# Gated linear attention with residual, then capacity-limited mixture-of-experts feed-forward

A Trainium2 kernel in raw Bass, and a series of changes to it. Each change is traced through the code, then its result is given.

The kernel normalises and projects the input, forms gates, runs attention, routes tokens and applies shared and expert feed-forward parts. The attention stage walks 32 tiles of 128 positions: three unrolled steps, seven loop trips of four steps, one last step and a `drain`. The Tensor engine (PE) fills the two PSUM banks of `ring` in numbered uses with decay logarithms, outputs and a per-batch state; the Scalar engine (ACT) empties them in the same order, and the semaphores `filled` and `emptied` count the uses. The Vector engine (DVE) weighs the decays in `weigh`, moves outputs from `psO` into the two `numc` buffers in `take`, and adds them to `g.xres` in `residual`. Pool prepares `kkw`, `vals` and `qsc` and scales `numc` in `normalise`; every hand-over between engines is a semaphore count.

## The inputs

The reference program's inputs, by name, type and shape:

~~~text
x: float32 [16, 256, 512]
ctx_2048: float32 [16, 256, 512]
g_xattn: float32 [1]
g_ffn: float32 [1]
L0_xattn_Wi: float32 [1536, 16]
L0_xattn_bi: float32 [16]
L0_xattn_Wf: float32 [1536, 16]
L0_xattn_bf: float32 [16]
L0_xattn_ln_scale: float32 [512]
L0_ffn_input_ids: int32 [4, 256]
L0_ffn_gate_w: float32 [16, 512]
L0_ffn_gate_b: float32 [16]
L0_ffn_W1: float32 [16, 352, 512]
L0_ffn_W3: float32 [16, 352, 512]
L0_ffn_W2: float32 [16, 512, 352]
L0_ffn_Ws1: float32 [352, 512]
L0_ffn_Ws3: float32 [352, 512]
L0_ffn_Ws2: float32 [512, 352]
~~~

## The kernel

This version passes the check below. Parts that the changes do not touch are left out, as marked.

~~~python
from contextlib import ExitStack
import numpy as np
import concourse.bass as bass
from concourse import mybir
F32 = mybir.dt.float32
F32R = mybir.dt.float32r
BF16 = mybir.dt.bfloat16
U32 = mybir.dt.uint32
ACT = mybir.ActivationFunctionType
ALU = mybir.AluOpType
AX = mybir.AxisListType
P = 128
B, S, D = 16, 256, 512
NH, DH = 16, 32
NT = B * S // P
DC = D // P
E, FI, CAP = 16, 352, 256
FC = -(-FI // P)
FLAST = FI - (FC - 1) * P
HB = B // 2
LN_EPS, CELL_EPS = 1e-5, 1e-6
SCALE = float(DH) ** -0.5
MASKED = -1e30
SMALL_E = 0.01
NOWHERE = 1.0e6
class Chain:
    def __init__(self, eng, sem):
        self.eng, self.sem, self.n, self.base = eng, sem, 0, 0
    def link(self, ins):
        self.n += 1
        ins.then_inc(self.sem, 1)
        self.eng.wait_ge(self.sem, self.base + self.n)
    def enter(self, i, per):
        self.static = self.n + self.base
        self.base, self.n, self.per = i * per + self.static, 0, per
    def leave(self, rounds):
        assert self.n == self.per, (self.n, self.per)
        self.base, self.n = 0, self.static + self.per * rounds
class Pools:
    def __init__(self, nc, ctx):
        self.nc, self.ctx = nc, ctx
    def sb(self, name, shape, dt=F32):
        return self.ctx.enter_context(self.nc.sbuf_tensor(name, shape, dt))
    def ps(self, name, shape, dt=F32):
        return self.ctx.enter_context(self.nc.psum_tensor(name, shape, dt))
    def sem(self, name):
        return self.ctx.enter_context(self.nc.semaphore(name))
def load_rows(eng, g, d, p, s):
    eng.dma_start(g.xres[:, bass.ds(4 * p, 4), :],
                  d.x[bass.ds(2 * p, 2)].rearrange("b (t p) d -> p (b t) d", p=P)).then_inc(g.x_in[s], 16)
def setup_stage(nc, g, d):
    with ExitStack() as ctx:
# ... lines 53 to 89 left out
        def _(act):
            for p in range(2):
                load_rows(act, g, d, p, p)
        @block.vector
        def _(dve):
            dve.wait_ge(loaded, 16 * 3)
            nc.vector.tensor_tensor(g.wc[:, :, :], wkv[:, 0, :, :], wkv[:, 1, :, :], ALU.add).then_inc(ch, 1)
def norm_project_stage(nc, g, d, first):
    tag = "g" if first else "r"
    PAIRS = B // 2
    with ExitStack() as ctx:
# ... lines 101 to 126 left out
        R0, LOOPS = 3, (PAIRS - 4) // 2
        def run(eng, step, drain, chain=None, per=0):
            for r in range(R0):
                step(0, r, False)
            with eng.Fori(0, LOOPS) as i:
                if chain:
                    chain.enter(i, per)
                for r in range(R0, R0 + 2):
                    step(i, r, False)
                if chain:
                    chain.leave(LOOPS)
            step(LOOPS, R0, True)
            drain(LOOPS, R0)
# ... lines 140 to 149 left out
            def load_x(p, s):
                load_rows(sp, g, d, p, s)
# ... lines 152 to 157 left out
            def refill(p, s):
                sp.wait_ge(var_ready, p + 1)
                load_x(p + 2, s)
# ... lines 161 to 211 left out
            def step(i, r, is_last):
                if not is_last:
                    measure(i, r + 1)
                norm(i, r)
# ... lines 216 to 218 left out
            def step(i, r, is_last):
                p, s = 2 * i + r, r % 2
                pool.wait_ge(var_ready, p + 1)
                if r >= 2:
                    pool.wait_ge(xn_ready, p - 1)
                nc.gpsimd.tensor_tensor(g.rs_stage[:, s, :], var[:, s, :], g.neghalf[:, 0:4], ALU.pow).then_inc(rs_ready, 1)
            run(pool, step, lambda i, r: None)
        @block.tensor
        def _(pe):
            def turn(i, r):
                p, s = 2 * i + r, r % 2
                pe.wait_ge(xn_ready, p + 1)
                for k in range(2):
                    if r >= 1:
                        pe.wait_ge(emptied, 2 * p + k - 1)
                    for c in range(DC):
                        for j in range(2):
# ... lines 236 to 238 left out
            def project(i, r):
                p, s = 2 * i + r, r % 2
                for k in range(2):
                    n = 2 * p + k
                    pe.wait_ge(xt_ready, n + 1)
                    if first and k == 0:
                        pe.wait_ge(c_in[s], 16 * i + 16 * (r // 2 + 1))
                    if r >= 1:
# ... lines 247 to 269 left out
            def step(i, r, is_last):
                turn(i, r)
                if r >= 1:
                    fold(i, r - 1)
                project(i, r)
            run(pe, step, fold)
        @block.scalar
        def _(act):
            def load_c(p, s):
                act.dma_start(cT[s][:, :, :, :],
                             d.ctxT[bass.ds(2 * p, 2)].rearrange("b (c p) t -> p b c t", p=P)).then_inc(c_in[s], 16)
            def copy(i, r):
                p = 2 * i + r
                for k in range(2):
# ... lines 284 to 288 left out
                    if first:
                        nc.scalar.activation(g.qT_all[:, bass.ds(n * DC, DC), :], psT[k][:, :, :],
                                             ACT.Copy).then_inc(emptied, 1)
            def sums(i, r):
                p = 2 * i + r
# ... lines 294 to 314 left out
            def step(i, r, is_last):
                if first and r >= 1 and not is_last:
                    load_c(2 * i + r + 1, (r + 1) % 2)
                copy(i, r)
                if r >= 1:
                    keep(i, r - 1)
                sums(i, r)
            run(act, step, keep)
def log1p_exp(nc, c, e, log_u, poly, mask):
    nc.vector.tensor_scalar(mask, e, SMALL_E, None, ALU.is_lt)
    c.link(nc.vector.tensor_scalar(poly, e, -0.25, 1.0 / 3.0, ALU.mult, ALU.add))
    c.link(nc.vector.tensor_tensor(poly, poly, e, ALU.mult))
    c.link(nc.vector.scalar_tensor_tensor(out=poly, in0=poly, scalar=0.5, in1=e, op0=ALU.subtract, op1=ALU.mult))
    c.link(nc.vector.scalar_tensor_tensor(out=poly, in0=poly, scalar=1.0, in1=e, op0=ALU.add, op1=ALU.mult))
    c.link(nc.vector.copy_predicated(log_u, mask.bitcast(U32), poly))
def gate_stage(nc, g, d):
    with ExitStack() as ctx:
# ... lines 332 to 335 left out
        F = a.sb("gF", [P, 2, S])
        am = a.sb("gam", [P, 2, 2, S])
        M = a.sb("gM", [P, 2, S])
# ... lines 339 to 342 left out
        psE = [a.ps(f"gpsE{k}", [P, 3, P]) for k in range(2)]
        chain, abs_ready, e_ready, exps_go, exps, ex_turned, saved = map(
            a.sem, ["gt_" + n for n in ("chain", "abs", "e", "exps_go", "exps", "ex_turned", "saved")])
        parts_ready, tanh_ready, part_made, rest_ready = map(a.sem, ("gt_parts", "gt_tanh", "gt_part_made", "gt_rest"))
        head_in = [a.sem(f"gt_head_in{k}") for k in range(2)]
        block = ctx.enter_context(nc.Block())
        @block.vector
        def _(dve):
            c = Chain(dve, chain)
            nc.vector.memset(ones[:, :], 1.0)
            dve.wait_ge(tanh_ready, 1)
            nc.vector.tensor_scalar(g.coef[:, :], g.coef[:, :], g.tanh[:, 0:1], None, ALU.mult)
            for k in range(2):
                dve.wait_ge(head_in[k], 16)
                last = nc.vector.tensor_scalar(f[:, k, :], head[:, k, 1, :], g.bias[:, 1:2], None, ALU.add)
            c.link(last)
            nc.vector.scalar_tensor_tensor(out=poly[:, :, :], in0=f[:, :, :], scalar=-1.0, in1=f[:, :, :], op0=ALU.mult,
# ... lines 360 to 364 left out
            for k in range(2):
                c.link(nc.vector.tensor_tensor_scan(F[:, k, :], ones[:, :], f[:, k, :], 0.0, ALU.mult, ALU.add))
                c.link(nc.vector.scalar_tensor_tensor(out=am[:, k, 0, :], in0=head[:, k, 0, :], scalar=g.bias[:, 0:1],
                                                      in1=F[:, k, :], op0=ALU.add, op1=ALU.subtract))
                c.link(nc.vector.tensor_tensor_scan(M[:, k, :], am[:, k, 0, :], am[:, k, 0, :], -3.0e38, ALU.max, ALU.max))
                nc.vector.tensor_scalar(am[:, k, 1, :], M[:, k, :], -1.0, None, ALU.mult)
                c.link(nc.vector.tensor_tensor(m[:, k, :], F[:, k, :], M[:, k, :], ALU.add))
                nc.vector.sem_inc(exps_go, 1)
                for q in range(3 if k == 1 else 0):
# ... lines 374 to 428 left out
def attention_stage(nc, g, d):
    with ExitStack() as ctx:
# ... lines 431 to 435 left out
        qsc = a.sb("qsc", [P, DC, P])
        kkw = a.sb("kkw", [P, NH, DH])
        vals = a.sb("vals", [P, 2, NH, DH])
        aml, amr = g.aml, g.amr
        dec = [a.sb(f"dec{c}", [P, 4, 4, P]) for c in range(2)]
        state = a.sb("state", [P, DC, 4, DH])
        back_w = a.sb("back_w", [P, 4, DH + 1])
        outT = a.sb("outT", [P, DC, P])
        numc = [a.sb(f"numc{c}", [P, NH, DH]) for c in range(2)]
        sq = a.sb("sq", [P, NH, DH])
        sm = a.sb("sm", [P, 2, 5, NH])
        psQ = a.ps("psQ", [P, 4, 512])
        ring = [a.ps(f"ring{k}", [P, 512]) for k in range(2)]
        psO = a.ps("psO", [P, 2, 512])
        (filled, emptied, v_ready, qk_done, c_done, inter_done, back_done, sq_ready, o_taken, red_done, ve_ready,
         t_ready, kk_ready, qsc_ready, state_zero, weights_set, chain, pch) = map(
            a.sem, ["at_" + n for n in (
                "filled", "emptied", "v_ready", "qk_done", "c_done", "inter_done", "back_done", "sq_ready", "o_taken",
                "red_done", "ve_ready", "t_ready", "kk_ready", "qsc_ready", "state_zero", "weights_set", "chain",
                "pool")])
        ctx_in = [a.sem(f"at_ctx_in{u}") for u in range(2)]
        em_in = a.sem("at_em_in")
        kT_in = [a.sem(f"at_kT_in{u}") for u in range(2)]
        q_in = [a.sem(f"at_q_in{u}") for u in range(2)]
        am_in = [a.sem(f"at_am_in{c}") for c in range(2)]
        block = ctx.enter_context(nc.Block())
        R0, RPL, LOOPS = 3, 4, 7
        assert R0 + RPL * LOOPS + 1 == NT
        USES = 22
        FIRST = (2, 7, 12, 18, 23, 29, 34)
        LAST2, OUT, STATE = 0, 2, 3
        def next2(r):
            return 4 - r % 2 if r > 0 else 3
        def bank(r, j):
            return ring[(FIRST[r] + j) % 2]
        def uses(i, r, j):
            return USES * i + FIRST[r] + j
        def state_use(i, r):
            return uses(i, r, STATE if r > 0 else STATE - 1)
        def run(eng, chain_obj, per, step, drain):
            for r in range(R0):
                step(0, r, False)
            with eng.Fori(0, LOOPS) as i:
                if chain_obj:
                    chain_obj.enter(i, per)
                for r in range(R0, R0 + RPL):
                    step(i, r, False)
                if chain_obj:
                    chain_obj.leave(LOOPS)
            step(LOOPS, R0, True)
            drain(LOOPS, R0)
        def batch(i, r):
            return 2 * i + r // 2
        @block.sync
        def _(sp):
            def load_keys(b, u):
                sp.dma_start(kT[u][:, :, :], d.ctxT[bass.ds(b, 1)].rearrange("b (c p) t -> p (b c) t", p=P)).then_inc(kT_in[u], 16)
                sp.dma_start(qst[u][:, :, :], g.qT_all[:, bass.ds(b * DC, DC), :]).then_inc(q_in[u], 16)
            def load_ctx(b, u):
                sp.dma_start(ctxs[u][:, :, :], d.ctx[bass.ds(b, 1)].rearrange("b (c p) d -> p (b c) d", p=P)).then_inc(ctx_in[u], 16)
# ... lines 496 to 505 left out
            def decays_done(n):
                i, r = (0, n) if n < R0 else divmod(n - R0, RPL)
                return uses(i, r if n < R0 else r + R0, LAST2 + 1) + 1
            load_decay(0, 0)
            load_keys(0, 0)
# ... lines 511 to 514 left out
            for b in range(1, B):
                if b >= 2:
                    sp.wait_ge(qk_done, 2 * b - 2)
                    sp.wait_ge(qsc_ready, b - 1)
                load_keys(b, b % 2)
                sp.wait_ge(filled, decays_done(2 * b - 2))
                load_decay(b, 0)
                sp.wait_ge(qsc_ready, b)
                load_em(b)
                if b + 1 < B:
                    sp.wait_ge(v_ready, 2 * b)
                    sp.wait_ge(kk_ready, b)
                    load_ctx(b + 1, (b + 1) % 2)
                sp.wait_ge(filled, decays_done(2 * b - 1))
                load_decay(b, 1)
        @block.tensor
        def _(pe):
            def ring_free(use):
                pe.wait_ge(emptied, use - 1)
            def decay(i, r, k, out):
                c = r % 2
                if k == 0:
                    pe.wait_ge(am_in[c], 64 * i + 32 * (r // 2 + 1))
                for gg in range(4):
                    h = 4 * gg + k
                    nc.tensor.matmul(out[:, gg * P:(gg + 1) * P], aml[32 * c:32 * c + 6, h, :], amr[32 * c:32 * c + 6, h, :],
                                     start=(gg == 0), stop=(gg == 3), skip_group_check=True)
                nc.tensor.matmul(out[:, :], g.identb[:, :], g.causal[:, :, :].rearrange("p a t -> p (a t)"), start=False,
                                 stop=True, skip_group_check=True).then_inc(filled, 1)
            def queries(i, r):
                n, u, c = 4 * i + r, (r // 2) % 2, r % 2
# ... lines 546 to 554 left out
                last.then_inc(qk_done, 1)
            def values(i, r, out):
                b, c = batch(i, r), r % 2
                if c == 1:
                    pe.wait_ge(qsc_ready, b + 1)
                    for gg in range(4):
                        last = nc.tensor.matmul(out[:, gg * P:(gg + 1) * P], state[:, gg, :, :].rearrange("p h d -> p (h d)"),
                                                qsc[:, gg, :], start=(gg == 0), stop=False, skip_group_check=True)
                    last.then_inc(inter_done, 1)
                pe.wait_ge(v_ready, 2 * b + c + 1)
                for gg in range(4):
                    for k in range(4):
                        last = nc.tensor.matmul(out[32 * k:32 * k + 32, gg * P:(gg + 1) * P], vals[:, c, 4 * gg + k, :],
                                                dec[c][:, k, gg, :], start=(c == 0 and gg == 0), stop=True,
                                                skip_group_check=True)
                last.then_inc(filled, 1)
            def gather_state(i, r, out):
                b = batch(i, r)
                pe.wait_ge(kk_ready, b + 1)
                pe.wait_ge(v_ready, 2 * b + 1)
                for gg in range(4):
                    for k in range(4):
                        h = 4 * gg + k
                        last = nc.tensor.matmul(out[32 * k:32 * k + 32, gg * DH:(gg + 1) * DH], kkw[:, h, :],
                                                vals[:, 0, h, :], start=True, stop=True)
                last.then_inc(filled, 1)
            def back(i, r, out_use):
                n = 4 * i + r
                pe.wait_ge(emptied, out_use + 1)
                if r >= 1:
                    pe.wait_ge(o_taken, n)
                for gg in range(4):
                    at = (gg % 2) * 132
                    last = nc.tensor.matmul(psO[:, gg // 2, at:at + 132], outT[:, gg, :],
                                            back_w[:, :, :].rearrange("p k e -> p (k e)"), start=True, stop=True)
                last.then_inc(back_done, 1)
            def step(i, r, is_last):
                use = lambda j: uses(i, r, j)
                queries(i, r)
                for k in range(2):
                    ring_free(use(LAST2 + k))
                    decay(i, r, 2 + k, bank(r, LAST2 + k))
                if r >= 1:
                    ring_free(use(OUT))
                    values(i, r - 1, bank(r, OUT))
                if r % 2 == 0:
                    j = STATE if r > 0 else STATE - 1
                    ring_free(use(j))
                    gather_state(i, r, bank(r, j))
                if not is_last:
                    ring_free(use(next2(r)))
                    decay(i, r + 1, 0, bank(r, next2(r)))
                if r >= 1:
                    back(i, r - 1, use(OUT))
                if not is_last:
                    ring_free(use(next2(r) + 1))
                    decay(i, r + 1, 1, bank(r, next2(r) + 1))
            def drain(i, r):
                pe.wait_ge(c_done, 4 * NT)
                ring_free(uses(i, r, OUT + 1))
                values(i, r, bank(r, OUT + 1))
                back(i, r, uses(i, r, OUT + 1))
            for k in range(2):
                decay(0, 0, k, ring[k])
            pe.wait_ge(weights_set, 1)
            run(pe, None, 0, step, drain)
        @block.scalar
        def _(act):
            def exps(r, k, use, src):
                act.wait_ge(filled, use + 1)
                nc.scalar.activation(dec[r % 2][:, k, :, :].rearrange("p a t -> p (a t)"), src[:, :],
                                     ACT.Exp).then_inc(emptied, 1)
            def keep_output(use, src):
                act.wait_ge(filled, use + 1)
                nc.scalar.activation(outT[:, :, :].rearrange("p c t -> p (c t)"), src[:, :], ACT.Copy).then_inc(emptied, 1)
            def keep_state(use, src):
                act.wait_ge(filled, use + 1)
                for k in range(4):
                    last = nc.scalar.activation(state[32 * k:32 * k + 32, :, k, :],
                                                src[32 * k:32 * k + 32, 0:DC * DH].rearrange("p (g e) -> p g e", e=DH),
                                                ACT.Copy, scale=SCALE)
                last.then_inc(emptied, 1)
            def square(i, r):
                n = 4 * i + r
                act.wait_ge(back_done, n + 1)
                if r >= 1:
                    act.wait_ge(red_done, n)
                o = psO[:, :, 0:264].rearrange("p a (h e) -> p a h e", e=DH + 1)[:, :, :, 0:DH]
                nc.scalar.activation(sq[:, :, :].rearrange("p (a h) d -> p a h d", a=2), o, ACT.Square).then_inc(sq_ready, 1)
            def step(i, r, is_last):
                use = lambda j: uses(i, r, j)
                for k in range(2):
                    exps(r, 2 + k, use(LAST2 + k), bank(r, LAST2 + k))
                if r >= 1:
                    keep_output(use(OUT), bank(r, OUT))
                if r % 2 == 0:
                    j = STATE if r > 0 else STATE - 1
                    keep_state(use(j), bank(r, j))
                if not is_last:
                    for k in range(2):
                        exps(r + 1, k, use(next2(r) + k), bank(r, next2(r) + k))
                if r >= 1:
                    square(i, r - 1)
            def drain(i, r):
                keep_output(uses(i, r, OUT + 1), bank(r, OUT + 1))
                square(i, r)
            for k in range(2):
                exps(0, k, k, ring[k])
            act.wait_ge(state_zero, 1)
            run(act, None, 0, step, drain)
        @block.vector
        def _(dve):
            c_ = Chain(dve, chain)
            def tm(kind, i, r):
                return g.tmE[:, kind, bass.ds(batch(i, r) * NH, NH)].rearrange("p (a h) -> p a h", a=2)
            def weigh(i, r, k, use):
                n, c = 4 * i + r, r % 2
                dve.wait_ge(emptied, use + 1)
                if k == 0:
                    dve.wait_ge(qk_done, n + 1)
                dk = dec[c][:, k, :, :].rearrange("p a t -> p (a t)")
                nc.vector.scalar_tensor_tensor(out=dk, in0=psQ[:, k, :], scalar=SCALE, in1=dk,
                                               op0=ALU.mult, op1=ALU.mult).then_inc(c_done, 1)
            def take(i, r):
                n, c = 4 * i + r, r % 2
                v = sm[:, r % 2]
                dve.wait_ge(sq_ready, n + 1)
                o = psO[:, :, 0:264].rearrange("p a (h e) -> p a h e", e=DH + 1)
                total = o[:, :, :, DH]
                half = lambda k: v[:, k, :].rearrange("p (a h) -> p a h", a=2)
                nc.vector.tensor_tensor(numc[c][:, :, :].rearrange("p (a h) d -> p a h d", a=2), o[:, :, :, 0:DH],
                                        g.coef[:, :].rearrange("p (a h d) -> p a h d", a=2, d=DH), ALU.mult)
                c_.link(nc.vector.scalar_tensor_tensor(out=half(0), in0=total, scalar=-1.0, in1=tm(1 + c, i, r),
                                                       op0=ALU.mult, op1=ALU.max))
                c_.link(nc.vector.tensor_tensor(half(1), total, half(0), ALU.max))
                nc.vector.sem_inc(o_taken, 1)
                c_.link(nc.vector.tensor_scalar(v[:, 1, :], v[:, 1, :], CELL_EPS, None, ALU.add))
                nc.vector.scalar_tensor_tensor(out=v[:, 2, :], in0=v[:, 1, :], scalar=CELL_EPS, in1=v[:, 1, :],
                                               op0=ALU.mult, op1=ALU.mult)
                c_.link(nc.vector.tensor_reduce(v[:, 3, :], sq[:, :, :], AX.X, ALU.add))
                nc.vector.sem_inc(red_done, 1)
                nc.vector.scalar_tensor_tensor(out=v[:, 4, :], in0=v[:, 3, :], scalar=1.0 / DH, in1=v[:, 2, :],
                                               op0=ALU.mult, op1=ALU.add).then_inc(ve_ready, 1)
            def residual(i, r):
                n = 4 * i + r
                dve.wait_ge(t_ready, n + 1)
                x = g.xres[:, bass.ds(n, 1), :].rearrange("p a d -> p (a d)")
                nc.vector.tensor_tensor(x, x, numc[r % 2][:, :, :].rearrange("p h d -> p (h d)"), ALU.add)
            nc.vector.memset(state[:, :, :, :], 0.0).then_inc(state_zero, 1)
            def decay_use(i, r, k):
                if k >= 2:
                    return uses(i, r, LAST2 + k - 2)
                return uses(i, r - 1, next2(r - 1) + k) if r > 0 else k
            def step(i, r, is_last):
                for k in range(4):
                    weigh(i, r, k, decay_use(i, r, k))
                if r >= 2:
                    residual(i, r - 2)
                if r >= 1:
                    take(i, r - 1)
            def drain(i, r):
                residual(i, r - 1)
                take(i, r)
                residual(i, r)
            run(dve, c_, 4 * 4, step, drain)
        @block.gpsimd
        def _(pool):
            c_ = Chain(pool, pch)
            c_.link(nc.gpsimd.memset(back_w[:, :, :], -1.0 / DH))
            for pattern, base, sign, compare, fill in (
                    ([[-DH, 4], [-1, DH + 1]], 0, 1, ALU.not_equal, 1.0 - 1.0 / DH),
                    ([[-DH, 4], [0, DH + 1]], 0, 1, ALU.is_ge, 0.0),
                    ([[DH, 4], [0, DH + 1]], DH - 2, -1, ALU.is_ge, 0.0)):
                c_.link(nc.gpsimd.affine_select(out=back_w[:, :, :], in_=back_w[:, :, :], compare_op=compare, fill=fill,
                                                base=base, pattern=pattern, channel_multiplier=sign))
            c_.link(nc.gpsimd.memset(back_w[:, :, DH:DH + 1], 0.0))
            nc.gpsimd.affine_select(out=back_w[:, :, DH:DH + 1], in_=back_w[:, :, DH:DH + 1], compare_op=ALU.not_equal,
                                    fill=1.0, base=1 - DH, pattern=[[-DH, 4], [0, 1]],
                                    channel_multiplier=1).then_inc(weights_set, 1)
            c_.link(nc.gpsimd.memset(vals[:, :, :, DH - 1:DH], 1.0))
            def keys(i, r):
                b, u = batch(i, r), (r // 2) % 2
                pool.wait_ge(ctx_in[u], 16 * i + 16 * (r // 4 + 1))
                if r >= 2:
                    pool.wait_ge(emptied, state_use(i, r - 2) + 1)
                kw = g.tmE[:, 0, bass.ds(b * NH, NH)].rearrange("p (h o) -> p h o", o=1).broadcast_to([P, NH, DH])
                nc.gpsimd.tensor_tensor(kkw[:, :, :], ctxs[u][:, 0, :].rearrange("p (h d) -> p h d", d=DH), kw,
                                        ALU.mult).then_inc(kk_ready, 1)
            def lift_values(i, r, c):
                b, u = batch(i, r), (r // 2) % 2
                v = ctxs[u][:, c, :].rearrange("p (h d) -> p h d", d=DH)
                nc.gpsimd.tensor_tensor(vals[:, c, :, 0:DH - 1], v[:, :, 0:DH - 1],
                                        v[:, :, DH - 1:DH].broadcast_to([P, NH, DH - 1]), ALU.subtract).then_inc(v_ready, 1)
            def scale_queries(i, r):
                b, u = batch(i, r), (r // 2) % 2
                pool.wait_ge(q_in[u], 16 * i + 16 * (r // 4 + 1))
                pool.wait_ge(em_in, 128 * i + 64 * (r // 2 + 1))
                if r >= 2:
                    pool.wait_ge(inter_done, b)
                nc.gpsimd.tensor_tensor(qsc[:, :, :], qst[u][:, :, P:S], emb[:, :, :], ALU.mult).then_inc(qsc_ready, 1)
            def normalise(i, r):
                n = 4 * i + r
                v = sm[:, r % 2]
                pool.wait_ge(ve_ready, n + 1)
                c_.link(nc.gpsimd.tensor_tensor(v[:, 4, :], v[:, 4, :], g.neghalf[:, 0:NH], ALU.pow))
                nc.gpsimd.tensor_tensor(numc[r % 2][:, :, :], numc[r % 2][:, :, :],
                                        v[:, 4, :].rearrange("p (h o) -> p h o", o=1).broadcast_to([P, NH, DH]),
                                        ALU.mult).then_inc(t_ready, 1)
            keys(0, 0)
            lift_values(0, 0, 0)
            def step(i, r, is_last):
                if r >= 1:
                    normalise(i, r - 1)
                if r % 2 == 0:
                    lift_values(i, r, 1)
                    scale_queries(i, r)
                elif not is_last:
                    keys(i, r + 1)
                    lift_values(i, r + 1, 0)
            run(pool, c_, 4, step, normalise)
def routing_stage(nc, g, d):
    with ExitStack() as ctx:
        a = Pools(nc, ctx)
        ab, e, lu, mask, sp, score, sel, tmp, pos = [a.sb("rt_" + n, [P, NT, E]) for n in
                                                     ("ab", "e", "lu", "mask", "sp", "score", "sel", "tmp", "pos")]
        oh = a.sb("rt_oh", [P, 2, NT, E])
        chosen = a.sb("rt_chosen", [P, NT, E], BF16)
        tot, keep, upto = [a.sb("rt_" + n, [P, E, NT]) for n in ("tot", "keep", "upto")]
        top = a.sb("rt_top", [P, NT, 8])
        topi = a.sb("rt_topi", [P, NT, 8], U32)
        idx, gk, pk, ok, slot = [a.sb("rt_" + n, [P, 2, NT]) for n in ("idx", "gk", "pk", "ok", "slot")]
        den = a.sb("rt_den", [P, NT])
        ps_before = a.ps("rt_before", [P, NT, E])
        ps_total = a.ps("rt_total", [P, NT, E])
        chain, abs_ready, e_ready, sp_ready, score_ready, chosen_ready, counted = map(
            a.sem, ["rt_" + n for n in ("chain", "abs", "e_ready", "sp_ready", "score_ready", "chosen_ready", "counted")])
        w_high, gk_ready, pool_chain = a.sem("rt_w_high"), a.sem("rt_gk"), a.sem("rt_pool")
        picked = a.sb("rt_picked", [P, 2, NT, E])
# ... lines 793 to 797 left out
        def _(pool):
# ... lines 799 to 806 left out
            while n > 1:
                c.link(nc.gpsimd.tensor_tensor(picked[:, :, :, 0:n], picked[:, :, :, 0:n], picked[:, :, :, n:2 * n], ALU.add))
                n //= 2
            nc.gpsimd.tensor_tensor(gk[:, :, :], picked[:, :, :, 0], picked[:, :, :, 1], ALU.add).then_inc(gk_ready, 1)
        @block.vector
        def _(dve):
            c = Chain(dve, chain)
            l = g.logits[:, :, :]
            nc.vector.scalar_tensor_tensor(out=ab[:, :, :], in0=l, scalar=-1.0, in1=l, op0=ALU.mult,
# ... lines 816 to 818 left out
            nc.vector.scalar_tensor_tensor(out=sp[:, :, :], in0=l, scalar=0.0, in1=lu[:, :, :], op0=ALU.max,
                                           op1=ALU.add).then_inc(sp_ready, 1)
            dve.wait_ge(score_ready, 1)
            bias = g.gate_b[:, :].rearrange("p (o e) -> p o e", o=1).broadcast_to([P, NT, E])
            c.link(nc.vector.tensor_tensor(sel[:, :, :], score[:, :, :], bias, ALU.add))
            for t in range(NT):
                last = nc.vector.max(top[:, t, :], sel[:, t, :])
# ... lines 826 to 830 left out
            for k in range(2):
                c.link(nc.vector.tensor_copy(idx[:, k, :], topi[:, :, k]))
                mine = idx[:, k, :].rearrange("p (t o) -> p t o", o=1).broadcast_to([P, NT, E])
                c.link(nc.vector.tensor_tensor(oh[:, k, :, :], ids, mine, ALU.is_equal))
            nc.vector.tensor_tensor(chosen[:, :, :], oh[:, 0, :, :], oh[:, 1, :, :], ALU.add).then_inc(chosen_ready, 1)
            c.link(nc.vector.memset(keep[:, :, :], 1.0))
            c.link(nc.vector.memset(keep[:, :, 0:1], 0.0))
            dve.wait_ge(counted, 1)
            c.link(nc.vector.tensor_copy(tot[:, :, :], ps_total[:, :, :].rearrange("p t e -> p e t")))
            flat = lambda x: x[:, :, :].rearrange("p e t -> p (e t)")
            c.link(nc.vector.tensor_tensor_scan(flat(upto), flat(keep), flat(tot), 0.0, ALU.mult, ALU.add))
            c.link(nc.vector.tensor_tensor(upto[:, :, :], upto[:, :, :], tot[:, :, :], ALU.subtract))
            c.link(nc.vector.tensor_tensor(pos[:, :, :], upto[:, :, :].rearrange("p e t -> p t e"), ps_before[:, :, :], ALU.add))
            for k in range(2):
                c.link(nc.vector.tensor_tensor(tmp[:, :, :], pos[:, :, :], oh[:, k, :, :], ALU.mult))
                c.link(nc.vector.tensor_reduce(pk[:, k, :], tmp[:, :, :], AX.X, ALU.add))
            c.link(nc.vector.tensor_scalar(ok[:, :, :], pk[:, :, :], float(CAP), None, ALU.is_lt))
            dve.wait_ge(gk_ready, 1)
            c.link(nc.vector.tensor_tensor(den[:, :], gk[:, 0, :], gk[:, 1, :], ALU.add))
            c.link(nc.vector.reciprocal(den[:, :], den[:, :]))
            c.link(nc.vector.tensor_tensor(gk[:, :, :], gk[:, :, :],
# ... lines 852 to 854 left out
            c.link(nc.vector.scalar_tensor_tensor(out=slot[:, :, :], in0=idx[:, :, :], scalar=float(CAP), in1=pk[:, :, :],
                                                  op0=ALU.mult, op1=ALU.add))
            c.link(nc.vector.tensor_scalar(ok[:, :, :], ok[:, :, :], -NOWHERE, NOWHERE, ALU.mult, ALU.add))
            c.link(nc.vector.tensor_tensor(slot[:, :, :], slot[:, :, :], ok[:, :, :], ALU.add))
            c.link(nc.vector.tensor_copy(g.slot[:, :, :], slot[:, :, :]))
        @block.scalar
# ... lines 861 to 877 left out
def load13(sp, g, d, expert, c):
    src = (d.ws13T[c * P:(c + 1) * P, :] if expert is None else
           d.w13T[bass.ds(expert, 1), c * P:(c + 1) * P, :].rearrange("e p n -> p (e n)"))
    sp.dma_start(g.raw13[:, c, :], src).then_inc(g.w_in[c], 16)
# ... lines 882 to 890 left out
def load_weights(sp, g, d, expert):
    for c in range(DC):
        load13(sp, g, d, expert, c)
    load2(sp, g, d, expert)
# ... lines 895 to 911 left out
def ffn_part(nc, g, d, b, a, kind, prev):
    shared, sending, collecting = kind != "experts", kind == "send", kind == "collect"
    COUNT = HB if shared else E
    FIRST = HB if collecting else 0
# ... lines 916 to 921 left out
    BEFORE = {"send": 0, "experts": 16, "collect": 16 * (E + 1)}[kind]
# ... lines 923 to 926 left out
    names += ["sent_ready", "hold"] if sending else []
    names += ["idx_ready", "hold", "chain", "done"] if collecting else []
    s = {n: a.sem(f"{tag}_{n}") for n in names}
    x_in = None if shared else [a.sem(f"{tag}_x_in{k}") for k in range(2)]
# ... lines 931 to 938 left out
    R0, LOOPS = 3, (COUNT - 4) // 2
    def run(eng, step, chain=None, per=0):
        for r in range(R0):
            step(0, r, False)
        with eng.Fori(0, LOOPS) as i:
            if chain:
                chain.enter(i, per)
            for r in range(R0, R0 + 2):
                step(i, r, False)
            if chain:
                chain.leave(LOOPS)
        step(LOOPS, R0, True)
    def split13_high(i, r):
# ... lines 952 to 959 left out
    END = (LOOPS, R0 + 1)
# ... lines 961 to 966 left out
        def next2(q):
            sp.wait_ge(s["wh2"], 2 * q)
            sp.wait_ge(s["wl2"], 2 * q)
            load2(sp, g, d, q)
        def split_done(per, high, low):
            sp.wait_ge(s[high], per * (1 if shared else COUNT))
            sp.wait_ge(s[low], per * (1 if shared else COUNT))
# ... lines 974 to 990 left out
                def step(i, r, is_last):
                    q = 2 * i + r
                    if r >= 2:
                        leave(q + (FIRST - 2), 1, 2 * q - 1)
                    leave(q, 0, 2 * q if r >= 2 else q + 1)
# ... lines 996 to 1030 left out
    def tensor(pe, finish):
# ... lines 1032 to 1046 left out
        def hidden(i, r, m):
# ... lines 1048 to 1067 left out
            last.then_inc(s["h_done"], 1)
        def back(i, r):
            q = 2 * i + r
            w, h = w2[wslot(r)], hs[r % 2]
            pe.wait_ge(s["hl_ready"], 3 * q + 3)
            if collecting:
                pe.wait_ge(s["wl2"], 2)
                pe.wait_ge(s["wh2"], 2)
            elif not sending:
                pe.wait_ge(s["wl2"], 2 * q + 2)
                pe.wait_ge(s["wh2"], 2 * q + 2)
            for j in range(2):
                if r >= 1:
                    pe.wait_ge(s["y_taken" if shared else "y_staged"], 2 * q - 1 + j)
                elif prev:
                    pe.wait_ge(prev.s["y_taken" if prev.shared else "y_staged"], 2 * prev.COUNT - 1 + j)
                for k in range(FC):
                    n = rows[k]
                    for p, (hp, wp) in enumerate(((0, 0), (0, 1), (1, 0))):
                        last = nc.tensor.matmul(psY[j][:, :], h[hp][0:n, k, j * P:(j + 1) * P], w[wp][0:n, k, :],
                                                start=(k == 0 and p == 0), stop=(k == FC - 1 and p == 2))
                last.then_inc(s["y_done"], 1)
# ... lines 1090 to 1094 left out
        def step(i, r, is_last):
            hidden(i, r, 0)
            hidden(i, r, 1)
            if not is_last:
                turn(i, r + 1)
            hidden(i, r, 2)
            if r >= 1:
                back(i, r - 1)
# ... lines 1103 to 1138 left out
        def step(i, r, is_last):
            if not shared and r == 0:
                act.wait_ge(prev.s["h_done"], 3 * prev.COUNT)
                split13_high(i, 1)
            silu(i, r, 0)
            silu(i, r, 1)
            high(i, r, 0)
            if sending and is_last:
                part.after.split13_high(0, 0)
            if not is_last:
                split_x(i, r + 1)
            if not shared and r >= 1 and not is_last:
                split13_high(i, r + 1)
            silu(i, r, 2)
            high(i, r, 1)
            high(i, r, 2)
            if not shared or collecting and r == 0 and not is_last:
                split2(i, r)
            if not shared and r >= 1:
                stage(i, r - 1)
        run(act, step)
        return (lambda: None) if shared else (lambda: stage(END[0], END[1] - 1))
    def vector(dve, finish):
        ch = Chain(dve, s["chain"]) if collecting else None
        row = lambda t: g.xres[:, bass.ds(t, 1), :].rearrange("p a n -> p (a n)")
        def normed(out, t):
            return nc.vector.tensor_scalar(out, row(t), g.mu_all[:, bass.ds(t, 1)], g.rs_all[:, bass.ds(t, 1)],
                                           ALU.subtract, ALU.mult)
# ... lines 1167 to 1189 left out
        def gated(i, r, m):
# ... lines 1191 to 1196 left out
            nc.vector.tensor_tensor(hh[0:n, m, :], sg[0:n, m, :], psH[m][0:n, 1, :], ALU.mult).then_inc(s["hh_done"], 1)
        def add(i, r):
            q = 2 * i + r
            for j in range(2):
                dve.wait_ge(s["y_done"], 2 * q + j + 1)
                x = row(2 * q + (2 * FIRST + j))
                nc.vector.scalar_tensor_tensor(out=x, in0=psY[j][:, :], scalar=g.tanh[:, 1:2], in1=x, op0=ALU.mult,
                                               op1=ALU.add).then_inc(s["y_taken"], 1)
        def send(i, r, k):
            q = 2 * i + r
# ... lines 1207 to 1211 left out
        def index(b, k):
            nc.vector.tensor_copy(gidx[k][:, :, :], g.slot[:, :, bass.ds(2 * b, 2)]).then_inc(s["idx_ready"], 1)
# ... lines 1214 to 1233 left out
        def step(i, r, is_last):
            q = 2 * i + r
            if shared and not is_last:
                fetch(i, r + 1)
            if collecting and r >= 2:
                dve.wait_ge(s["y_taken"], 2 * q - 2)
                collect(q + (FIRST - 2), 1, q - 1)
                index(q + (FIRST - 1), 1)
            if not shared and r == 0:
                for c in range(DC):
                    split13_rest(i, 1, c)
            if sending:
                send(i, r, 0)
                send(i, r, 1)
            gated(i, r, 0)
            if sending:
                send(i, r, 2)
                send(i, r, 3)
            gated(i, r, 1)
            if sending and is_last:
                for c in range(DC):
                    part.after.split13_rest(0, 0, c)
            if not is_last:
                split_x(i, r + 1)
            if not shared and r >= 1 and not is_last:
                for c in range(DC):
                    split13_rest(i, r + 1, c)
            if r == 0:
                gated(i, r, 2)
            if collecting:
                collect(q, 0, q + 1)
                index(q + FIRST if is_last else q + 1, 0)
            if r >= 1:
                gated(i, r, 2)
            if not shared or collecting and r == 0 and not is_last:
                split2(i, r)
            if shared and r >= 1:
                add(i, r - 1)
        def drain():
            i, r = END
            q = 2 * i + r
            if shared:
                add(i, r - 1)
            if collecting:
                dve.wait_ge(s["y_taken"], 2 * q)
                collect(q + (FIRST - 2), 1, q - 1)
                collect(q + (FIRST - 1), 0, q + 1)
# ... lines 1281 to 1312 left out
        def step(i, r, is_last):
            q = 2 * i + r
            for m in range(FC):
                if sending and m < 2:
                    scatter(i, r, 2 * m)
                    scatter(i, r, 2 * m + 1)
                rest(i, r, m)
                if collecting and r >= 2 and m == 0:
                    gather(1, 2 * q + 1)
            if collecting:
                gather(0, 2 * q + 2 if r >= 2 else q + 3)
# ... lines 1324 to 1347 left out
        def _(sp):
            for part in parts:
                part.sync(sp, None)
        @block.tensor
        def _(pe):
            finish = lambda: None
            for part in parts:
                finish = part.tensor(pe, finish)
            finish()
# ... lines 1357 to 1424 left out
def kernel(**inputs):
# ... lines 1426 to 1444 left out
    ins = {name: nc.dram_tensor(name, a.shape, _mybir.dt.from_np(a.dtype), kind="ExternalInput").ap()
# ... lines 1446 to 1456 left out
def program(nc, ins):
    out = nc.dram_tensor("out", (B, S, D), F32, kind="ExternalOutput").ap()
    gt = nc.dram_tensor("gates", (2, B, NH, S), F32, kind="Internal").ap()
    am = nc.dram_tensor("am", (2, 3, B, NH, S), BF16, kind="Internal").ap()
    em = nc.dram_tensor("em", (B, NH, P), F32, kind="Internal").ap()
    disp = nc.dram_tensor("disp", (E * CAP, D), F32, kind="Internal").ap()
    yexp = nc.dram_tensor("yexp", (E * CAP, D), F32, kind="Internal").ap()
    build(nc, Dram(ins, out, gt, am, em, disp, yexp))
~~~

## The check

Each version is built for the chip and then run in the instruction-level simulator with its race detector on. The run must end, and the outputs must be finite and agree with the reference within bounds. A version can fail by a data race (a PSUM bank conflict among them), a semaphore race, a deadlock, NaN or inf, wrong values, a read of memory that it has not written, or a refusal by the build. The simulator fills memory that was never written with NaN and refuses most reads of bytes that still belong to an earlier tile.

## Change 1, to the kernel above

~~~diff
--- before.py
+++ after.py
@@ -448,10 +448,10 @@
         ring = [a.ps(f"ring{k}", [P, 512]) for k in range(2)]
         psO = a.ps("psO", [P, 2, 512])
         (filled, emptied, v_ready, qk_done, c_done, inter_done, back_done, sq_ready, o_taken, red_done, ve_ready,
-         t_ready, kk_ready, qsc_ready, state_zero, weights_set, chain, pch) = map(
+         x_done, t_ready, kk_ready, qsc_ready, state_zero, weights_set, chain, pch) = map(
             a.sem, ["at_" + n for n in (
                 "filled", "emptied", "v_ready", "qk_done", "c_done", "inter_done", "back_done", "sq_ready", "o_taken",
-                "red_done", "ve_ready", "t_ready", "kk_ready", "qsc_ready", "state_zero", "weights_set", "chain",
+                "red_done", "ve_ready", "x_done", "t_ready", "kk_ready", "qsc_ready", "state_zero", "weights_set", "chain",
                 "pool")])
         ctx_in = [a.sem(f"at_ctx_in{u}") for u in range(2)]
         em_in = a.sem("at_em_in")
@@ -462,16 +462,14 @@
         R0, RPL, LOOPS = 3, 4, 7
         assert R0 + RPL * LOOPS + 1 == NT
         USES = 22
-        FIRST = (2, 7, 12, 18, 23, 29, 34)
+        FIRST = (2, 6, 12, 17, 23, 28, 34)
         LAST2, OUT, STATE = 0, 2, 3
         def next2(r):
-            return 4 - r % 2 if r > 0 else 3
+            return 3 + r % 2 if r > 0 else 2
         def bank(r, j):
             return ring[(FIRST[r] + j) % 2]
         def uses(i, r, j):
             return USES * i + FIRST[r] + j
-        def state_use(i, r):
-            return uses(i, r, STATE if r > 0 else STATE - 1)
         def run(eng, chain_obj, per, step, drain):
             for r in range(R0):
                 step(0, r, False)
@@ -597,10 +595,9 @@
                 if r >= 1:
                     ring_free(use(OUT))
                     values(i, r - 1, bank(r, OUT))
-                if r % 2 == 0:
-                    j = STATE if r > 0 else STATE - 1
-                    ring_free(use(j))
-                    gather_state(i, r, bank(r, j))
+                if r % 2 == 1:
+                    ring_free(use(STATE))
+                    gather_state(i, r, bank(r, STATE))
                 if not is_last:
                     ring_free(use(next2(r)))
                     decay(i, r + 1, 0, bank(r, next2(r)))
@@ -611,9 +608,9 @@
                     decay(i, r + 1, 1, bank(r, next2(r) + 1))
             def drain(i, r):
                 pe.wait_ge(c_done, 4 * NT)
-                ring_free(uses(i, r, OUT + 1))
-                values(i, r, bank(r, OUT + 1))
-                back(i, r, uses(i, r, OUT + 1))
+                pe.wait_ge(emptied, uses(i, r, STATE) + 1)
+                values(i, r, bank(r, STATE + 1))
+                back(i, r, uses(i, r, STATE + 1))
             for k in range(2):
                 decay(0, 0, k, ring[k])
             pe.wait_ge(weights_set, 1)
@@ -647,9 +644,8 @@
                     exps(r, 2 + k, use(LAST2 + k), bank(r, LAST2 + k))
                 if r >= 1:
                     keep_output(use(OUT), bank(r, OUT))
-                if r % 2 == 0:
-                    j = STATE if r > 0 else STATE - 1
-                    keep_state(use(j), bank(r, j))
+                if r % 2 == 1:
+                    keep_state(use(STATE), bank(r, STATE))
                 if not is_last:
                     for k in range(2):
                         exps(r + 1, k, use(next2(r) + k), bank(r, next2(r) + k))
@@ -679,6 +675,8 @@
                 n, c = 4 * i + r, r % 2
                 v = sm[:, r % 2]
                 dve.wait_ge(sq_ready, n + 1)
+                if r >= 2:
+                    dve.wait_ge(x_done, n - 1)
                 o = psO[:, :, 0:264].rearrange("p a (h e) -> p a h e", e=DH + 1)
                 total = o[:, :, :, DH]
                 half = lambda k: v[:, k, :].rearrange("p (a h) -> p a h", a=2)
@@ -699,7 +697,8 @@
                 n = 4 * i + r
                 dve.wait_ge(t_ready, n + 1)
                 x = g.xres[:, bass.ds(n, 1), :].rearrange("p a d -> p (a d)")
-                nc.vector.tensor_tensor(x, x, numc[r % 2][:, :, :].rearrange("p h d -> p (h d)"), ALU.add)
+                nc.vector.tensor_tensor(x, x, numc[r % 2][:, :, :].rearrange("p h d -> p (h d)"),
+                                        ALU.add).then_inc(x_done, 1)
             nc.vector.memset(state[:, :, :, :], 0.0).then_inc(state_zero, 1)
             def decay_use(i, r, k):
                 if k >= 2:
@@ -736,13 +735,15 @@
                 b, u = batch(i, r), (r // 2) % 2
                 pool.wait_ge(ctx_in[u], 16 * i + 16 * (r // 4 + 1))
                 if r >= 2:
-                    pool.wait_ge(emptied, state_use(i, r - 2) + 1)
+                    pool.wait_ge(filled, uses(i, r - 1, STATE) + 1)
                 kw = g.tmE[:, 0, bass.ds(b * NH, NH)].rearrange("p (h o) -> p h o", o=1).broadcast_to([P, NH, DH])
                 nc.gpsimd.tensor_tensor(kkw[:, :, :], ctxs[u][:, 0, :].rearrange("p (h d) -> p h d", d=DH), kw,
                                         ALU.mult).then_inc(kk_ready, 1)
             def lift_values(i, r, c):
                 b, u = batch(i, r), (r // 2) % 2
                 v = ctxs[u][:, c, :].rearrange("p (h d) -> p h d", d=DH)
+                if c == 1 and r >= 2:
+                    pool.wait_ge(filled, uses(i, r, OUT) + 1)
                 nc.gpsimd.tensor_tensor(vals[:, c, :, 0:DH - 1], v[:, :, 0:DH - 1],
                                         v[:, :, DH - 1:DH].broadcast_to([P, NH, DH - 1]), ALU.subtract).then_inc(v_ready, 1)
             def scale_queries(i, r):
~~~

The change renumbers the ring uses, moves `gather_state` and `keep_state` to odd steps, adds `x_done` between `residual` and `take`, and puts `filled` waits in `keys` and `lift_values`. Two things are to be checked: whether every `values` that reads `state` follows the matching `keep_state`, and whether the PE `drain` and the ACT `drain` name the same ring use and bank for the last output.

`values` reads `state` only when `c == 1`, so in `step` PE runs it at an even `r`, one step after the matching `gather_state`. At `r = 2` the wait `ring_free(use(OUT))` asks for `emptied` ≥ 13 while the state was use 9; at `r = 4` it is 24 against use 20, at `r = 6` 35 against 31. The PE `drain` asks for 175, which `keep_state` of use 174 supplies. Each read follows its `keep_state`.

PE `drain` fills use 154 + 17 + 4 = 175 in `ring[1]`. ACT `drain` still calls `keep_output(uses(i, r, OUT + 1), bank(r, OUT + 1))`, which is use 174 in `ring[0]`. Its wait, `filled` ≥ 175, is met by `gather_state`, and its increment releases `back` at 176.

`gather_state` wrote only columns 0 to 127. The Trainium skill's page "PSUM — Partial Sum Buffer" says unwritten bytes keep their data, so the other columns still hold the masked decay logarithms of use 172, with `MASKED = -1e30`. After `back_w` magnitudes of at least 3e28 remain, and `square` overflows float32 to infinity.

Verdict: it produces NaN or inf.

Result: the version produced NaN or inf.

~~~text
NonfiniteError: dt.float32@psO_set:[[1024, 128], [512, 2], [33, 8], [1, 32]]_acted has 29952 nonfinite elements, 45.703125%
~~~

## Change 2, to the kernel above

~~~diff
--- before.py
+++ after.py
@@ -736,13 +736,15 @@
                 b, u = batch(i, r), (r // 2) % 2
                 pool.wait_ge(ctx_in[u], 16 * i + 16 * (r // 4 + 1))
                 if r >= 2:
-                    pool.wait_ge(emptied, state_use(i, r - 2) + 1)
+                    pool.wait_ge(filled, uses(i, r - 1, STATE) + 1)
                 kw = g.tmE[:, 0, bass.ds(b * NH, NH)].rearrange("p (h o) -> p h o", o=1).broadcast_to([P, NH, DH])
                 nc.gpsimd.tensor_tensor(kkw[:, :, :], ctxs[u][:, 0, :].rearrange("p (h d) -> p h d", d=DH), kw,
                                         ALU.mult).then_inc(kk_ready, 1)
             def lift_values(i, r, c):
                 b, u = batch(i, r), (r // 2) % 2
                 v = ctxs[u][:, c, :].rearrange("p (h d) -> p h d", d=DH)
+                if c == 1 and r >= 2:
+                    pool.wait_ge(filled, uses(i, r, OUT) + 1)
                 nc.gpsimd.tensor_tensor(vals[:, c, :, 0:DH - 1], v[:, :, 0:DH - 1],
                                         v[:, :, DH - 1:DH].broadcast_to([P, NH, DH - 1]), ALU.subtract).then_inc(v_ready, 1)
             def scale_queries(i, r):
~~~

The change makes `keys` wait on `filled` at the `STATE` use of the preceding step instead of on `emptied`, and adds a `filled` wait to `lift_values` for the second half of `vals`. Two things are to be checked: whether the count awaited in `keys` follows `gather_state`'s last read of `kkw` and is reached without Pool's next output, and whether the count awaited in `lift_values` follows the `values` that reads `vals[:, 1]`.

`keys` with `r` = 2, 4, 6 rewrites `kkw`, last read by `gather_state` at uses 4, 15, 26. The new wait names `uses(i, r - 1, STATE)`, which is use 10, 21, 32. At an odd step `next2` is 3, so that use is the next tile's first `decay`. The Trainium skill's page "TensorE: Matmul & The Clock Gate" says matmuls complete in program order, so `filled` ≥ 11 follows use 4, and also the `values` of use 9 that reads `vals[:, 0]`.

Pool reaches these `keys` calls only after `normalise` has waited for `ve_ready`. That increment follows `sq_ready`, which follows `back_done`, and PE issues that `back` after the `decay` in question. The count is already there, without any new Pool output.

`lift_values` with `c == 1` waits for use 14, 25 or 36 at `OUT`. Those are the `values` of the odd tile, the last reader of `vals[:, 1]`. Its `v_ready` and `qsc_ready` counts came from Pool two steps earlier, and `normalise` of that same tile has again waited behind it. No circle forms.

Verdict: it passes the check.

Result: the version passed the check.

## Change 3, on top of change 2

~~~diff
--- before.py
+++ after.py
@@ -736,7 +736,7 @@
                 b, u = batch(i, r), (r // 2) % 2
                 pool.wait_ge(ctx_in[u], 16 * i + 16 * (r // 4 + 1))
                 if r >= 2:
-                    pool.wait_ge(filled, uses(i, r - 1, STATE) + 1)
+                    pool.wait_ge(emptied, state_use(i, r - 2) + 1)
                 kw = g.tmE[:, 0, bass.ds(b * NH, NH)].rearrange("p (h o) -> p h o", o=1).broadcast_to([P, NH, DH])
                 nc.gpsimd.tensor_tensor(kkw[:, :, :], ctxs[u][:, 0, :].rearrange("p (h d) -> p h d", d=DH), kw,
                                         ALU.mult).then_inc(kk_ready, 1)
~~~

The change returns the wait in `keys` to `emptied` at `state_use(i, r - 2)` and keeps the `filled` wait in `lift_values`. Two things are to be checked: whether that `emptied` count implies that `gather_state` has finished reading `kkw` and `vals[:, 0]`, and whether `values` for the even tile has also finished with `vals[:, 0]` before `lift_values` rewrites it.

`keys` with `r` = 2, 4, 6 waits for `emptied` to pass uses 4, 15, 26, that is counts 5, 16, 27. The increment sits on the last activation of `keep_state`, which first waited for `filled` at the same use. `gather_state` raises that from its sixteenth matmul, and matmuls complete in program order. All its reads of `kkw` and `vals[:, 0]` are therefore over.

The even tile's `values` runs at `OUT` of the following step, uses 9, 20, 31, so the count in `keys` does not cover it, and `lift_values` with `c == 0` has no wait of its own. Pool's odd step begins with `normalise(i, r - 1)` for that same even tile. It waits for `ve_ready`; `take` gives that after `sq_ready`, `square` waits for `back_done`, `back` waits for `emptied` of the output, and `keep_output` waits for the `filled` that `values` raised. The reads of `vals[:, 0]` are finished before Pool gets to the rewrite.

The retained wait with `c == 1` names uses 14, 25, 36. `normalise` of the odd tile already stands behind those uses, so it cannot stall Pool in a circle.

Verdict: it passes the check.

Result: the version passed the check.

## Change 4, on top of change 2

~~~diff
--- before.py
+++ after.py
@@ -448,10 +448,10 @@
         ring = [a.ps(f"ring{k}", [P, 512]) for k in range(2)]
         psO = a.ps("psO", [P, 2, 512])
         (filled, emptied, v_ready, qk_done, c_done, inter_done, back_done, sq_ready, o_taken, red_done, ve_ready,
-         t_ready, kk_ready, qsc_ready, state_zero, weights_set, chain, pch) = map(
+         x_done, t_ready, kk_ready, qsc_ready, state_zero, weights_set, chain, pch) = map(
             a.sem, ["at_" + n for n in (
                 "filled", "emptied", "v_ready", "qk_done", "c_done", "inter_done", "back_done", "sq_ready", "o_taken",
-                "red_done", "ve_ready", "t_ready", "kk_ready", "qsc_ready", "state_zero", "weights_set", "chain",
+                "red_done", "ve_ready", "x_done", "t_ready", "kk_ready", "qsc_ready", "state_zero", "weights_set", "chain",
                 "pool")])
         ctx_in = [a.sem(f"at_ctx_in{u}") for u in range(2)]
         em_in = a.sem("at_em_in")
@@ -462,16 +462,14 @@
         R0, RPL, LOOPS = 3, 4, 7
         assert R0 + RPL * LOOPS + 1 == NT
         USES = 22
-        FIRST = (2, 7, 12, 18, 23, 29, 34)
+        FIRST = (2, 6, 12, 17, 23, 28, 34)
         LAST2, OUT, STATE = 0, 2, 3
         def next2(r):
-            return 4 - r % 2 if r > 0 else 3
+            return 3 + r % 2 if r > 0 else 2
         def bank(r, j):
             return ring[(FIRST[r] + j) % 2]
         def uses(i, r, j):
             return USES * i + FIRST[r] + j
-        def state_use(i, r):
-            return uses(i, r, STATE if r > 0 else STATE - 1)
         def run(eng, chain_obj, per, step, drain):
             for r in range(R0):
                 step(0, r, False)
@@ -597,10 +595,9 @@
                 if r >= 1:
                     ring_free(use(OUT))
                     values(i, r - 1, bank(r, OUT))
-                if r % 2 == 0:
-                    j = STATE if r > 0 else STATE - 1
-                    ring_free(use(j))
-                    gather_state(i, r, bank(r, j))
+                if r % 2 == 1:
+                    ring_free(use(STATE))
+                    gather_state(i, r, bank(r, STATE))
                 if not is_last:
                     ring_free(use(next2(r)))
                     decay(i, r + 1, 0, bank(r, next2(r)))
@@ -611,9 +608,9 @@
                     decay(i, r + 1, 1, bank(r, next2(r) + 1))
             def drain(i, r):
                 pe.wait_ge(c_done, 4 * NT)
-                ring_free(uses(i, r, OUT + 1))
-                values(i, r, bank(r, OUT + 1))
-                back(i, r, uses(i, r, OUT + 1))
+                pe.wait_ge(emptied, uses(i, r, STATE) + 1)
+                values(i, r, bank(r, STATE + 1))
+                back(i, r, uses(i, r, STATE + 1))
             for k in range(2):
                 decay(0, 0, k, ring[k])
             pe.wait_ge(weights_set, 1)
@@ -647,16 +644,15 @@
                     exps(r, 2 + k, use(LAST2 + k), bank(r, LAST2 + k))
                 if r >= 1:
                     keep_output(use(OUT), bank(r, OUT))
-                if r % 2 == 0:
-                    j = STATE if r > 0 else STATE - 1
-                    keep_state(use(j), bank(r, j))
+                if r % 2 == 1:
+                    keep_state(use(STATE), bank(r, STATE))
                 if not is_last:
                     for k in range(2):
                         exps(r + 1, k, use(next2(r) + k), bank(r, next2(r) + k))
                 if r >= 1:
                     square(i, r - 1)
             def drain(i, r):
-                keep_output(uses(i, r, OUT + 1), bank(r, OUT + 1))
+                keep_output(uses(i, r, STATE + 1), bank(r, STATE + 1))
                 square(i, r)
             for k in range(2):
                 exps(0, k, k, ring[k])
@@ -679,6 +675,8 @@
                 n, c = 4 * i + r, r % 2
                 v = sm[:, r % 2]
                 dve.wait_ge(sq_ready, n + 1)
+                if r >= 2:
+                    dve.wait_ge(x_done, n - 1)
                 o = psO[:, :, 0:264].rearrange("p a (h e) -> p a h e", e=DH + 1)
                 total = o[:, :, :, DH]
                 half = lambda k: v[:, k, :].rearrange("p (a h) -> p a h", a=2)
@@ -699,7 +697,8 @@
                 n = 4 * i + r
                 dve.wait_ge(t_ready, n + 1)
                 x = g.xres[:, bass.ds(n, 1), :].rearrange("p a d -> p (a d)")
-                nc.vector.tensor_tensor(x, x, numc[r % 2][:, :, :].rearrange("p h d -> p (h d)"), ALU.add)
+                nc.vector.tensor_tensor(x, x, numc[r % 2][:, :, :].rearrange("p h d -> p (h d)"),
+                                        ALU.add).then_inc(x_done, 1)
             nc.vector.memset(state[:, :, :, :], 0.0).then_inc(state_zero, 1)
             def decay_use(i, r, k):
                 if k >= 2:
@@ -708,13 +707,13 @@
             def step(i, r, is_last):
                 for k in range(4):
                     weigh(i, r, k, decay_use(i, r, k))
+                if r >= 1:
+                    take(i, r - 1)
                 if r >= 2:
                     residual(i, r - 2)
-                if r >= 1:
-                    take(i, r - 1)
             def drain(i, r):
+                take(i, r)
                 residual(i, r - 1)
-                take(i, r)
                 residual(i, r)
             run(dve, c_, 4 * 4, step, drain)
         @block.gpsimd
@@ -765,14 +764,14 @@
             keys(0, 0)
             lift_values(0, 0, 0)
             def step(i, r, is_last):
-                if r >= 1:
-                    normalise(i, r - 1)
                 if r % 2 == 0:
                     lift_values(i, r, 1)
                     scale_queries(i, r)
                 elif not is_last:
                     keys(i, r + 1)
                     lift_values(i, r + 1, 0)
+                if r >= 1:
+                    normalise(i, r - 1)
             run(pool, c_, 4, step, normalise)
 def routing_stage(nc, g, d):
     with ExitStack() as ctx:
~~~

The change renumbers the ring uses, moves the state gather to odd steps, runs `take` before `residual` under an `x_done` wait, and puts `normalise` last in Pool's `step`. Two things are to be checked: whether PE and ACT agree on the use and bank of every ring fill, `drain` included, and whether the `filled` waits alone protect `kkw` and `vals` from early rewriting without a cycle of waits.

PE and ACT walk the same list. Step 0 takes uses 2 to 5. Step 1 takes decays 6 and 7, `OUT` 8, `STATE` 9 and next decays 10 and 11; step 2 takes 12, 13, `OUT` 14, then 15 and 16. Step 6 ends at 38, and the next trip starts at 22 + 17 = 39. The last step takes 171 to 174, and both `drain` functions name `STATE + 1`, use 175 in `ring[1]`.

In odd steps `keys` waits for the `STATE` fill, so `gather_state` has read `kkw` and `vals[:, 0]`, and `values` one use earlier has read `vals[:, 0]` too. In even steps from 2 on `lift_values` waits for the `OUT` fill that read `vals[:, 1]`. At step n PE needs `v_ready` ≥ n, and Pool reaches that count in step n − 2; `kk_ready` and `qsc_ready` come equally early. No circle closes.

`take` of tile n waits for `x_done` ≥ n − 1, which includes `residual` of tile n − 2. DVE issued that one step earlier, and its `t_ready` comes from Pool's step n − 1. `numc` is safe.

Verdict: it passes the check.

Result: the version passed the check.

## Change 5, on top of change 4

~~~diff
--- before.py
+++ after.py
@@ -608,7 +608,7 @@
                     decay(i, r + 1, 1, bank(r, next2(r) + 1))
             def drain(i, r):
                 pe.wait_ge(c_done, 4 * NT)
-                pe.wait_ge(emptied, uses(i, r, STATE) + 1)
+                ring_free(uses(i, r, STATE + 1))
                 values(i, r, bank(r, STATE + 1))
                 back(i, r, uses(i, r, STATE + 1))
             for k in range(2):
~~~

The change replaces the explicit `emptied` wait in the PE `drain` with `ring_free(uses(i, r, STATE + 1))`, which waits for a count one lower. Two things are to be checked: whether `bank(r, STATE + 1)` has been emptied of its earlier use before `values` writes it, and whether the last `keep_state` has finished writing `state` before `values` reads it.

`uses(7, 3, STATE + 1)` is 154 + 17 + 4 = 175, in `ring[(17 + 4) % 2]`, which is `ring[1]`. `ring_free` waits for `emptied` ≥ 174, so uses 0 to 173 have been evacuated. The previous occupant of `ring[1]` is use 173, the output of tile 30 that `keep_output` copied. The bank is free.

`gather_state` of the last step is use 174. `keep_state` evacuates it with four activations into `state`, and only the last of them raises `emptied`, to 175. The awaited 174 is complete before any of the four has finished. The final `values` has `c == 1` and begins with matmuls that read `state`.

The other waits before it are no help. `c_done` at `4 * NT` depends on decays through use 172, `qsc_ready` ≥ 16 on Pool's scaled queries, and `back` of tile 30 on use 173. In the ordinary steps the count at `OUT` lies several uses beyond the state. Here PE reads `state` while ACT is still writing it, and a chip could multiply by the previous batch's state as well.

Verdict: it fails with a data race.

Result: the version failed with a data race.

~~~text
RaceCondition: Single-core race (core 0)
READ(state) without proper synchronization with prior op WRITE(state) which is Activation instruction #336, but this READ is only synchronized with Activation instructions through #335.
Prior Instruction I-2467 : ACT Activation wait:S[at_filled]>=175 out=[dt.float32@state_set:[[512, 32], [128, 4], [1, 32]]] in=[dt.float32@ring0_set:[[512, 32], [1, 128]], 0, 0.1767766952966369, 0] func=ActivationFunctionType.Copy 
Current Instruction I-2261 :  PE Matmult wait:S[at_qsc_ready]>=16 out=[dt.float32@ring1_set:[[512, 128], [1, 128]]] in=[dt.float32@qsc_set:[[512, 128], [1, 128]], dt.float32@state_set:[[512, 128], [1, 128]]] start_tensor_calc=True stop_tensor_calc=False tile_size=(128, 128) tile_position=(0, 0) 
~~~

## Change 6, to the kernel above

~~~diff
--- before.py
+++ after.py
@@ -611,9 +611,9 @@
                     decay(i, r + 1, 1, bank(r, next2(r) + 1))
             def drain(i, r):
                 pe.wait_ge(c_done, 4 * NT)
-                ring_free(uses(i, r, OUT + 1))
-                values(i, r, bank(r, OUT + 1))
-                back(i, r, uses(i, r, OUT + 1))
+                pe.wait_ge(emptied, uses(i, r, STATE) + 1)
+                values(i, r, bank(r, STATE + 1))
+                back(i, r, uses(i, r, STATE + 1))
             for k in range(2):
                 decay(0, 0, k, ring[k])
             pe.wait_ge(weights_set, 1)
~~~

The change makes the PE `drain` wait for `emptied` at `uses(i, r, STATE) + 1` and run its last `values` and `back` on use `STATE + 1`. Two things are to be checked: whether the awaited `emptied` count can be reached before that `values` runs, and whether `keep_output` in the ACT `drain` reads the use and bank that `values` fills.

With this kernel's `FIRST`, `uses(7, 3, STATE)` is 154 + 18 + 3 = 175, so PE's `drain` waits for `emptied` ≥ 176. At `r = 3` no state is gathered, since `gather_state` runs only when `r % 2 == 0`. The last step fills 172 and 173 with decays and 174 with the output of tile 30. With uses 0 to 174 evacuated, `emptied` stands at 175.

The 176th increment has one source left, `keep_output` in ACT's `drain`. It names `uses(i, r, OUT + 1)`, which is 175, and waits for `filled` ≥ 176. PE has raised `filled` 175 times, and the next increment is on the `values` call behind its own wait. PE waits for ACT's evacuation of a fill that PE has not made, and ACT waits for that fill. Neither can move.

A second fault lies behind this one. `values` would write use 176 in `ring[0]`, while `keep_output` reads use 175 in `ring[1]`, and `back` would ask for `emptied` ≥ 177. The wait precedes both, so the circle is met first.

Verdict: it deadlocks.

Result: the version deadlocked.

~~~text
DeadlockException: Deadlock detected!
simulate(): machine quiescent with 11 timeline(s) still parked — deadlock:
  Core 0: PE waits for ACT, ACT waits for PE.
  The program has branches, so an instruction said to be still to come may never run.
  Core 0: PE is stuck at I-2266 (EventSemaphore, just before kernel.py:561): at_emptied (Sem135) is 175 and must be >= 176. ACT I-2481 (Activation, kernel.py:629) would add 1, but ACT is stuck at it.
  Core 0: ACT is stuck at I-2481 (Activation, kernel.py:629): at_filled (Sem134) is 175 and must be >= 176. PE I-2287 (Matmult, kernel.py:567) would add 1, but comes 20 instructions after I-2266, where PE is stuck.
[cut]
~~~
